# A change to a kernel

A Trainium2 kernel in raw Bass. Each change is traced through the code before it is run; then its result is given, and at the end why.

## The inputs

From the reference program:

~~~python
kernel_name = 'mk_gnn_preln_d4_gnn_r8_a6dd3f'
~~~

The reference program's inputs, by name, type and shape:

~~~text
x: float32 [6250, 64]
src: int32 [200000]
dst: int32 [200000]
edge_attr_16: float32 [200000, 16]
edge_attr_32: float32 [200000, 32]
L0_gnn_W_msg: float32 [2, 144, 128]
L0_gnn_b_msg: float32 [2, 128]
L0_gnn_W_ih: float32 [2, 192, 128]
L0_gnn_W_hh: float32 [2, 192, 64]
L0_gnn_b_ih: float32 [2, 192]
L0_gnn_b_hh: float32 [2, 192]
L1_gnn_W1: float32 [64, 128]
L1_gnn_b1: float32 [128]
L1_gnn_W2: float32 [128, 64]
L1_gnn_b2: float32 [64]
L2_gnn_W_l: float32 [64, 64]
L2_gnn_b_l: float32 [64]
L2_gnn_W_r: float32 [64, 64]
L2_gnn_W_e: float32 [16, 64]
L2_gnn_b_e: float32 [64]
L3_gnn_W1: float32 [64, 160]
L3_gnn_b1: float32 [64]
L3_gnn_W2: float32 [64, 64]
L3_gnn_b2: float32 [64]
L3_gnn_w_ih: float32 [192, 64]
L3_gnn_w_hh: float32 [192, 64]
L3_gnn_b_ih: float32 [192]
L3_gnn_b_hh: float32 [192]
~~~

## The kernel

This version passes the check below. Parts that the changes do not touch are left out, as marked.

~~~python
import concourse.bass as bass
from concourse import mybir
from contextlib import ExitStack
P = 128
N = 6250
E = 200000
H = 64
F16, F32 = 16, 32
NT = -(-N // P)
TB = 4
NB = -(-NT // TB)
NTP = NB * TB
CH = -(-E // P)
CHE = CH + 12
CHP = 13 * P
PAD_DST = 8191
GC = 6
TH = 3
GMAX = (CH + GC) * 171 >> 10
RAW = 2 * GC
# ... lines 21 to 24 left out
DW = 8
# ... lines 26 to 28 left out
WK = 7
WP = NW // WK
WC = NT * DW
GW = 2
GS = 3
GWMAX = -(-(CH + GW) // GW)
# ... lines 35 to 46 left out
ds = bass.ds
def take(eng, sem, n=1):
    eng.wait_ge(sem, n)
    eng.sem_inc(sem, -n)
def gnn(nc, D, out):
    with ExitStack() as ctx:
        def sb(name, shape, dt=f32):
            return ctx.enter_context(nc.sbuf_tensor(name, shape, dt))
        def ps(name, shape):
            return ctx.enter_context(nc.psum_tensor(name, shape, f32))
        def sem(name):
            return ctx.enter_context(nc.semaphore(name))
# ... lines 59 to 67 left out
        pair = part3(NTP, 2 * H)
        pair_flat = pair.rearrange("p t f -> p (t f)")
        auxT = part(NTP * P)[0:H, :]
        q = part3(NTP, H)
# ... lines 72 to 76 left out
        uT = part(TB * P)
        aT = part(TB * P)
        stage = part3(TB, 2 * H)
        x = sb("x", [P, NTP, H])
        x_flat = x[:, :, :].rearrange("p t f -> p (t f)")
        h = sb("h", [P, NTP, H])
# ... lines 83 to 86 left out
        deg = sb("deg", [P, NTP])
        mu = sb("mu", [P, NTP])
        rstd = sb("rstd", [P, NTP])
        dinv = sb("dinv", [P, NTP])
        rcnt = sb("rcnt", [P, NTP])
        has = sb("has", [P, NTP])
        src_i = sb("src_i", [P, CHP], i32)
        dst_f = sb("dst_f", [P, CHP])
# ... lines 95 to 99 left out
        win_tab = x_flat[0:1, 0:2 * NW].bitcast(i32).rearrange("o (w a) -> o w a", a=2)
        flag = sb("flag", [1, 4], i32)
        iota_h = sb("iota_h", [P, WC], f16)
        wbase = x_flat[:, 2 * NW:3 * NW]
# ... lines 104 to 113 stand in the diff
        zeros = sb("zeros", [P, RBLK])
        pwf = sb("pwf", [P, 2])
        pw = sb("pw", [P, 2], bf16)
        pw_i = sb("pw_i", [P, 4], i32)
        W = {k: sb("sb_" + k, list(a.shape)) for k, a in D.items() if k[0] == "w"}
# ... lines 119 to 124 left out
        cidx = scr[:, 2 * CHP:3 * CHP]
# ... lines 126 to 129 left out
        onehot = sb("onehot", [P, GC, P], bf16)
        e16r = sb("e16r", [P, GC, E16W])
        e16s = sb("e16s", [P, GC, E16W], bf16)
# ... lines 133 to 135 left out
        hi_end = 2 * NW + GS * GW * WC // 2
        oh_hi = pair_flat[:, 2 * NW:hi_end].bitcast(bf16).rearrange(
            "p (i j c) -> p i j c", i=GS, j=GW)
        oh_lo = pair_flat[:, hi_end:hi_end + GS * GW * P // 2].bitcast(bf16).rearrange(
            "p (i j c) -> p i j c", i=GS, j=GW)
        cand = sb("cand", [P, TB, H])
        dif = sb("dif", [P, TB, H])
        cand_flat = cand[:, :, :].rearrange("p t f -> p (t f)")
        dif_flat = dif[:, :, :].rearrange("p t f -> p (t f)")
# ... lines 145 to 150 left out
        last_f = sb("last_f", [P, NTP])
        cidx0 = sb("cidx0", [P, RBMAX])
        last_i = sb("last_i", [P, NTP], i32)
        lp = [0]
        def late_part(width):
            lp[0] += width
            assert lp[0] <= 2 * CHP
            return late[:, lp[0] - width:lp[0]]
        def late_part3(n, f):
            return late_part(n * f).rearrange("p (n f) -> p n f", f=f)
        def parts3(a):
            return a.bitcast(bf16).rearrange("p (n f) -> p n f", f=3 * H)
        onehotT = late_part(GC * P // 2).bitcast(bf16).rearrange("p (b e) -> p b e", b=TH)
        e32t = late_part3(TH, P)[0:2 * F32]
        gath = parts3(late_part(GC * 3 * H // 2))
        relu_s = parts3(ored_f[:, 0:GC * 3 * H // 2])
        relu_r = ored_f[:, GC * 3 * H // 2:GC * 3 * H // 2 + GC * H].rearrange("p (b f) -> p b f", b=TH)
# ... lines 168 to 174 stand in the diff
        ps_t = ps("ps_t", [P, 512])
        ps_a = ps("ps_a", [P, 512])
        ps_g = ps("ps_g", [P, TB, 256])
        ps_d = ps_g[:, :, :].rearrange("p (b c) f -> p b (c f)", b=2)
        ps_m = ps("ps_m", [P, 512])
        bank_z = [ps_z[0], ps_z[1], ps_t]
        bank_t = [ps_a[:, 0:2 * P], ps_m[:, 0:2 * P],
                  ps_g[:, 0:1, :].rearrange("p a f -> p (a f)")]
# ... lines 183 to 202 left out
        s_woh = [sem(f"s_woh{i}") for i in range(GS)]
        s_win = sem("s_win")
        s_winf = [sem("s_winf0"), sem("s_winf1")]
        s_at = [sem("s_at0"), sem("s_at1")]
        s_ast = [sem("s_ast0"), sem("s_ast1")]
        s_atf = [sem("s_atf0"), sem("s_atf1")]
        s_build = sem("s_build")
        s_al = [sem(f"s_al{j}") for j in range(4)]
        s_alf = [sem(f"s_alf{j}") for j in range(4)]
        s_or = sem("s_or")
        s_d = sem("s_d")
        s_df = sem("s_df")
# ... lines 215 to 220 left out
        s_v = sem("s_v")
# ... lines 222 to 224 left out
        s_oh = sem("s_oh")
        s_seg = [sem(f"s_seg{b}") for b in range(TH)]
# ... lines 227 to 229 left out
        s_rawf = [sem(f"s_rawf{b}") for b in range(TH)]
# ... lines 231 to 235 left out
        s_stf = sem("s_stf")
# ... lines 237 to 243 left out
        s_g = [sem(f"s_g{j}") for j in range(GC)]
        s_gf = [sem(f"s_gf{b}") for b in range(TH)]
        s_acc = sem("s_acc")
        s_accf = sem("s_accf")
        s_et = [sem(f"s_et{b}") for b in range(TH)]
        s_etf = [sem(f"s_etf{b}") for b in range(TH)]
        s_tr = sem("s_tr")
        s_ohT = sem("s_ohT")
        s_z = sem("s_z")
        s_r1 = sem("s_r1")
        s_rl = sem("s_rl")
# ... lines 255 to 265 stand in the diff
        def upper(a):
            return a.bitcast(bf16).rearrange("p n (f w) -> p n f w", w=2)[:, :, :, 1]
        def bc(ap2, n):
            return ap2.unsqueeze(2).broadcast_to([ap2.shape[0], ap2.shape[1], n])
        def first_chunk(eng, lo, g, size=GC, last=CH + GC - 1):
            return nc.s_assert_within(eng.snap(lo + g * size), 0, last, skip_runtime_bounds_check_because=
                                      "the last group starts at or below this chunk")
        def thirds(eng, ng, new, fin, lo=None, fin_first=False):
            def group(g, first):
                c = g if lo is None else first_chunk(eng, lo, g)
                for b in range(TH):
                    if not fin_first:
                        new(c, b)
                    if not (first and b == 0):
# ... lines 280 to 287 left out
        def load_windows(eng, t, w):
            _, vals = nc.values_load_multi_w_load_instructions(
                win_tab[0:1, ds(t * WT + w * WL, WL), :].rearrange("o w a -> o (w a)"), engines=[eng.engine],
# ... lines 291 to 295 left out
        def load_range(eng, t, which=(0, 1)):
            lim = [(0, CH - 1), (1, GMAX), (0, NT * GMAX), (1, RBMAX)]
            return [eng.value_load(tile_tab[0:1, ds(t, 1), k], min_val=lim[k][0], max_val=lim[k][1]) for k in which]
# ... lines 299 to 306 left out
        def _(sp):
# ... lines 308 to 310 left out
            for k in consts:
                sp.dma_start(W[k][:, :], D[k]).then_inc(s_load, 16)
# ... lines 313 to 328 left out
            def store(t, b):
                take(sp, s_at[b])
                sp.dma_start(a_dram[ds(t, 1), :, :].rearrange("o p c -> p (o c)"), amat_w[b]).then_inc(s_ast[b], 16)
            def stored(b):
                take(sp, s_ast[b], 16)
                sp.sem_inc(s_atf[b], 1)
# ... lines 335 to 342 left out
            def load_tile(t, b):
                take(sp, s_alf[b])
                sp.dma_start(amat_w[b], a_dram[ds(t, 1), :, :].rearrange("o p c -> p (o c)")).then_inc(s_al[b], 16)
# ... lines 346 to 350 left out
            def write_table():
                sp.dma_start(table.rearrange("(t p) f -> p t f", p=P), hsp[:, :, :]).then_inc(s_tw, 16)
                take(sp, s_tw, 16)
                sp.sem_inc(s_twd, 1)
# ... lines 355 to 369 left out
            with sp.Fori(0, NT) as t:
                lo, ng = load_range(sp, t)
                with sp.Fori(0, ng) as g:
                    c = first_chunk(sp, lo, g)
                    for b in range(TH):
                        take(sp, s_etf[b])
                        sp.dma_start(e32t[:, b, :], D["e32c"][ds((c + 2 * b) * F32, 2 * F32), :]).then_inc(s_et[b], 16)
            take(sp, s_out)
            sp.dma_start(out, x[:, :, :].rearrange("p t f -> p (t f)")).then_inc(s_load, 16)
# ... lines 379 to 385 stand in the diff
            pool.sem_inc(s_df, 1)
            pool.iota(pcol_i[:, :], [[0, 1]], base=0, channel_multiplier=1)
            pool.iota(cidx_i, [[1, CHP]], base=1, channel_multiplier=0)
            pool.iota(rkey_i.rearrange("p (k o) -> p k o", o=2), [[P, RBLK // 2], [0, 2]], base=1, channel_multiplier=0)
            pool.memset(ident[:, :], 0.0).then_inc(s_pool, 1)
            take(pool, s_pool)
            pool.affine_select(out=ident[:, :], in_=ident[:, :], compare_op=ALU.not_equal, fill=1.0,
                               base=0, pattern=[[-1, P]], channel_multiplier=1)
            pool.memset(ident_h[:, :], 0.0).then_inc(s_pool, 1)
# ... lines 395 to 401 stand in the diff
            pool.memset(ones_c[:, :], 1.0)
            pool.memset(flag[:, :], 0)
            pool.memset(lohi[:, :], 0.0).then_inc(s_cst, 1)
# ... lines 405 to 409 left out
            pool.sem_inc(s_lgd, 1)
            take(pool, s_tab)
            def spread():
                take(pool, s_twd)
                with pool.Fori(0, NT) as t:
                    lo, ng = load_range(pool, t)
                    with pool.Fori(0, ng) as g:
                        c = first_chunk(pool, lo, g)
                        for b in range(TH):
                            take(pool, s_gf[b])
                            pool.tensor_copy(idx_st[:, 2 * b:2 * b + 2], src_i[:, ds(c + 2 * b, 2)]).then_inc(s_idx, 1)
# ... lines 421 to 432 left out
        def _(act):
            def norm():
                take(act, s_sq)
# ... lines 436 to 458 stand in the diff
                    if i == 0:
                        take(act, s_sp1)
                    act.activation(parts[:, t0:t1, 0:H], rows[:, t0:t1, :], ACT.Copy, scale=scale).then_inc(s_sp2, 1)
# ... lines 462 to 468 left out
            with act.Fori(0, NT) as t:
                (ng,) = load_range(act, t, (1,))
                take(act, s_rawz)
                with act.Fori(0, ng) as g:
                    for b in range(TH):
                        take(act, s_raw)
                        act.copy(raw[:, ds(g * RAW + b * (RAW // TH), RAW // TH)],
                                 bank_z[b][:, 0:RAW // TH]).then_inc(s_rawf[b], 1)
# ... lines 477 to 480 left out
            def build_tile(b):
                take(act, s_atf[b])
                for w in range(WT):
                    take(act, s_win)
                    act.activation(amat[b][:, :, w * DW:(w + 1) * DW],
                                   ps_z[w % 2][:, 0:WC].rearrange("p (s d) -> p s d", d=DW), ACT.Copy,
                                   scale=1.0 / SCALE, saturate=False).then_inc(s_winf[w % 2], 1)
                act.drain().then_inc(s_at[b], 1)
            with act.Fori(0, NT // 2) as i:
                build_tile(0)
                build_tile(1)
# ... lines 492 to 498 stand in the diff
            split(hsp, h, q, SCALE)
# ... lines 500 to 519 stand in the diff
                take(act, s_tr)
                act.copy(onehotT[:, b, :], bank_t[b]).then_inc(s_ohT, 1)
            def fin(b):
                take(act, s_z)
                act.sem_inc(s_gf[b], 1)
                act.activation(relu_s[:, 2 * b:2 * b + 2, 0:H],
                               bank_z[b][:, 0:2 * H].rearrange("p (j f) -> p j f", j=2), ACT.Relu).then_inc(s_r1, 1)
# ... lines 527 to 531 left out
        def _(pe):
            zero64 = zrow[0:1, 0:H]
            def spread(k, edge_net=False):
                total = pe.value_load(tile_tab[0:1, NT:NT + 1, 2], min_val=0, max_val=NT * GMAX)
                first = pe.snap(total * k * big)
                with pe.Fori(0, NT) as t:
                    ng, before = load_range(pe, t, (1, 2))
                    take(pe, s_accf)
                    pe.matmul(ps_acc[:, 0:3 * H], zrow_h[0:1, 0:P], zrow_h[0:1, 0:3 * H], start=True, stop=False)
                    def add(g):
                        landed = pe.snap((first + before + g + 1) * 16)
                        for b in range(TH):
                            for j in (2 * b, 2 * b + 1):
                                take(pe, s_oh)
                                pe.wait_ge(s_g[j], landed)
                                m = pe.matmul(ps_acc[:, 0:3 * H], onehot[:, j, :], gath[:, j, :], start=False, stop=False)
                            m.then_inc(s_seg[b], 1)
                    def new(g, b):
                        landed = pe.snap((first + before + g + 1) * 16)
                        z = bank_z[b][:, 0:2 * H]
                        for i in range(2):
                            take(pe, s_oh)
                            m = pe.matmul(bank_t[b][:, i * P:(i + 1) * P], onehot[:, 2 * b + i, :], ident_h[:, :],
# ... lines 555 to 557 left out
                        pe.matmul(z, e32t[:, b, :], W["w_e3"][:, :], start=True, stop=False).then_inc(s_etf[b], 1)
                        take(pe, s_ohT)
                        for i in range(2):
                            for p in range(3):
                                pe.matmul(z[:, i * H:(i + 1) * H], onehotT[:, b, i * P:(i + 1) * P],
                                          qsp[:, ds(t, 1), p * H:(p + 1) * H], start=False, stop=False)
# ... lines 564 to 569 left out
                    def fin(b):
                        take(pe, s_rl)
                        for j in (2 * b, 2 * b + 1):
                            m = pe.matmul(ps_acc[:, 0:3 * H], onehot[:, j, :], relu_s[:, j, :], start=False, stop=False)
                        m.then_inc(s_seg[b], 1)
                    if edge_net:
                        thirds(pe, ng, new, fin)
                    else:
                        with pe.Fori(0, ng) as g:
                            add(g)
                    pe.matmul(ps_acc[:, 0:3 * H], zrow_h[0:1, 0:P], zrow_h[0:1, 0:3 * H],
                              start=False, stop=True).then_inc(s_acc, 1)
            def front(u, hh):
                take(pe, s_stg)
                if u:
                    for j in range(TB):
# ... lines 586 to 607 stand in the diff
                    take(pe, s_al[b], 16)
                    take(pe, s_df)
                    for i in range(NT):
                        last = pe.matmul(ps_d[:, b % 2, 0:3 * H], amat[b][:, i, :], hsp[:, i, :],
                                         start=(i == 0), stop=(i == NT - 1))
                    last.then_inc(s_d, 1)
# ... lines 614 to 617 left out
            def build_tile(t):
                with pe.Fori(0, WT // WL) as w:
                    for i, _, _, ng in load_windows(pe, t, w):
                        take(pe, s_winf[i])
                        def group(first):
                            u = i if first else 2
                            for j in range(GW):
                                take(pe, s_wsem)
                                pe.matmul(ps_z[i][:, 0:WC], oh_lo[:, u, j, :], oh_hi[:, u, j, :],
                                          start=first and j == 0, stop=False).then_inc(s_woh[u], 1)
# ... lines 628 to 631 left out
                        pe.matmul(ps_z[i][:, 0:1], zrow_h[0:1, 0:P], zrow_h[:, 0:1], start=False,
# ... lines 633 to 635 left out
            with pe.Fori(0, NT) as t:
                lo, ng = load_range(pe, t)
                take(pe, s_stf)
                pe.matmul(ps_m[:, 0:E16W], zrow_h[0:1, 0:P], zrow_h[0:1, 0:E16W], start=True, stop=False)
                with pe.Fori(0, ng) as g:
                    c = first_chunk(pe, lo, g)
                    for b in range(TH):
                        take(pe, s_rawf[b])
                        for i in range(2):
                            j = 2 * b + i
                            take(pe, s_oh)
                            if i:
                                take(pe, s_e3)
                            m = pe.matmul(bank_z[b][:, 2 * i:2 * i + 2], onehot[:, j, :], pw[:, :], start=True, stop=True)
                            if i:
                                m.then_inc(s_raw, 1)
                        for i in range(2):
                            j = 2 * b + i
                            for part_of in (upper(e16a[:, ds(c + j, 1), :]), upper(e16r[:, j:j + 1, :]), e16s[:, j:j + 1, :]):
                                m = pe.matmul(ps_m[:, 0:E16W], onehot[:, j, :], part_of, start=False, stop=False)
                        m.then_inc(s_seg[b], 1)
                pe.matmul(ps_m[:, 0:E16W], zrow_h[0:1, 0:P], zrow_h[0:1, 0:E16W], start=False, stop=True).then_inc(s_st, 1)
            take(pe, s_build)
            with pe.Fori(0, NT) as t:
# ... lines 660 to 665 stand in the diff
            pe.matmul(ps_m[0:1, 0:1], ones_c[:, :], lohi[:, 7:8], start=True, stop=True).then_inc(s_flag1, 1)
            take(pe, s_flag)
            big = pe.value_load(flag[0:1, 0:1], min_val=0, max_val=1)
            with pe.If(big):
# ... lines 670 to 672 left out
                with pe.If(big):
                    spread(k)
                with pe.Else():
                    dense()
# ... lines 677 to 705 stand in the diff
        @block.vector
        def _(v):
            def link(ins):
                ins.then_inc(s_v, 1)
                take(v, s_v)
            def block_of(buf, b):
                return buf[:, ds(b * TB, TB), :]
            def norm():
                link(v.reduce_sum(mu[:, :], x[:, :, :], AX))
                link(v.tensor_scalar(mu[:, :], mu[:, :], 1.0 / H, None, ALU.mult))
                v.tensor_tensor(pair[:, :, H:], x[:, :, :], bc(mu[:, :], H), ALU.subtract).then_inc(s_sq, 1)
                take(v, s_sqd)
                link(v.reduce_sum(rstd[:, :], pair[:, :, 0:H], AX))
                link(v.tensor_scalar(rstd[:, :], rstd[:, :], 1.0 / H, EPS, ALU.mult, ALU.add))
                v.reciprocal(rstd[:, :], rstd[:, :]).then_inc(s_sq, 1)
                take(v, s_sqd)
# ... lines 722 to 733 stand in the diff
                    take(v, s_r1)
                    link(v.scalar_tensor_tensor(out=rest, in0=bank_z[b][:, 0:2 * H].rearrange("p (j f) -> p j f", j=2),
                                                scalar=0.0, in1=relu_s[:, j, 0:H], op0=ALU.max, op1=ALU.subtract))
                    link(v.tensor_copy(relu_s[:, j, H:2 * H], rest))
                    v.tensor_tensor(relu_s[:, j, 2 * H:], rest, relu_s[:, j, H:2 * H], ALU.subtract).then_inc(s_rl, 1)
                with v.Fori(0, NT) as t:
# ... lines 740 to 748 stand in the diff
                        with v.Fori(0, ng) as g:
                            c = first_chunk(v, lo, g)
                            for b in range(TH):
                                new(c, b)
                    take(v, s_acc)
                    link(v.tensor_reduce(pair[:, ds(t, 1), 0:H],
                                         ps_acc[:, 0:3 * H].rearrange("p (k f) -> p f k", k=3), AX, ALU.add))
# ... lines 756 to 776 stand in the diff
                    take(v, s_sp2)
                    v.scalar_tensor_tensor(out=rest[:, t0:t1, :], in0=rows[:, t0:t1, :], scalar=scale,
                                           in1=parts[:, t0:t1, 0:H], op0=ALU.mult, op1=ALU.subtract).then_inc(s_sp1, 1)
                for t0, t1 in SPLIT:
                    take(v, s_sp2)
                    v.tensor_tensor(rest[:, t0:t1, :], rest[:, t0:t1, :], parts[:, t0:t1, H:2 * H],
                                    ALU.subtract).then_inc(s_sp1, 1)
                for _ in SPLIT:
                    take(v, s_sp2)
            def dense(check=False):
                v.sem_inc(s_hsp, 1)
                def tile(t, b):
# ... lines 789 to 792 left out
                    v.sem_inc(s_alf[b], 1)
                    link(v.tensor_reduce(pair[:, ds(t, 1), 0:H],
                                         ps_d[:, b % 2, 0:3 * H].rearrange("p (k f) -> p f k", k=3), AX, ALU.add))
                    v.sem_inc(s_df, 1)
# ... lines 797 to 800 left out
            def build_tile(t):
                with v.Fori(0, WT // WL) as w:
                    for i, k, lo, ng in load_windows(v, t, w):
                        def group(g, u):
                            c = first_chunk(v, lo, g, GW, CHP - GW)
                            take(v, s_woh[u], GW)
                            v.tensor_scalar(rel[:, u, 0:GW], key[:, ds(c, GW)], wbase[:, ds(t * WT + w * WL + k, 1)],
                                            None, ALU.add).then_inc(s_v, 1)
                            for j in range(GW):
                                v.tensor_scalar(oh_lo[:, u, j, :], iota_h[:, 0:P],
                                                src_lo[:, ds(c + j, 1)], None, ALU.is_equal)
                            take(v, s_v)
                            for j in range(GW):
                                v.tensor_scalar(oh_hi[:, u, j, :], iota_h[:, :], rel[:, u, j:j + 1], None,
                                                ALU.is_equal).then_inc(s_wsem, 1)
# ... lines 816 to 818 left out
                                group(g, 2)
            v.wait_ge(s_cst, 1)
            v.wait_ge(s_load, 16 * n_load)
# ... lines 822 to 828 stand in the diff
            link(v.tensor_copy(dst_f[:, :], dst_i))
            v.tensor_reduce(mm13[:, 0, :], dst_cm.rearrange("p (k e) -> p k e", e=P), AX, ALU.min)
            v.tensor_reduce(mm13[:, 1, :], dst_cm.rearrange("p (k e) -> p k e", e=P), AX, ALU.max).then_inc(s_mm, 1)
            sh = cpick.bitcast(i32)
            link(v.tensor_scalar(sh, dst_i, 3, None, ALU.logical_shift_right))
            link(v.tensor_scalar(src_lo, sh, float(WC), None, ALU.mult))
            link(v.tensor_scalar(sh, dst_i, DW - 1, None, ALU.bitwise_and))
            link(v.tensor_tensor(src_lo, src_lo, sh, ALU.add))
            link(v.tensor_scalar(sh, src_i[:, :], 7, None, ALU.logical_shift_right))
            link(v.tensor_scalar(cidx_f, sh, float(DW), None, ALU.mult))
            link(v.tensor_tensor(key, src_lo, cidx_f, ALU.add))
# ... lines 840 to 844 left out
            link(v.tensor_scalar(lohi[:, 5:6], pcol[:, :], float(P // 2 - 1), None, ALU.add))
            link(v.tensor_copy(pw_i[:, 3:4], lohi[:, 5:6]))
            link(v.tensor_scalar(pw_i[:, 1:2], pw_i[:, 3:4], 23, None, ALU.logical_shift_left))
            link(v.tensor_tensor(pwf[:, 1:2], pw_i[:, 1:2].bitcast(f32), lohi[:, 4:5], ALU.mult))
            link(v.tensor_tensor(pwf[:, 0:1], pw_i[:, 1:2].bitcast(f32), pwf[:, 1:2], ALU.subtract))
            v.tensor_copy(pw[:, :], pwf[:, :]).then_inc(s_cst2, 1)
            link(v.tensor_scalar(lohi[:, 2:3], pcol[:, :], float(P), None, ALU.mult))
            link(v.tensor_scalar(lohi[:, 3:4], lohi[:, 2:3], float(P - 1), None, ALU.add))
            for k in range(WK):
                last = v.tensor_scalar(wedge[:, 0, k:k + 1], pcol[:, :], float(WK * DW), float(k * DW), ALU.mult, ALU.add)
            link(last)
            link(v.tensor_scalar(wedge[:, 1, :], wedge[:, 0, :], float(DW - 1), None, ALU.add))
            v.wait_ge(s_mmb, 32)
            for k in range(WK):
                link(v.scalar_tensor_tensor(out=cpick, in0=cmin, scalar=wedge[:, 1, k:k + 1], in1=cidx,
                                            op0=ALU.is_le, op1=ALU.mult))
                link(v.reduce_max(wlohi[:, k, 1:2], cpick, AX))
            link(v.scalar_tensor_tensor(out=cpick, in0=cmin, scalar=lohi[:, 3:4], in1=cidx,
                                        op0=ALU.is_le, op1=ALU.mult))
            link(v.reduce_max(lohi[:, 1:2], cpick, AX))
            link(v.tensor_scalar(cidx, cidx, -1.0, float(CHP + 1), ALU.mult, ALU.add))
            for k in range(WK):
                link(v.scalar_tensor_tensor(out=cpick, in0=cmax, scalar=wedge[:, 0, k:k + 1], in1=cidx,
                                            op0=ALU.is_ge, op1=ALU.mult))
                link(v.reduce_max(wlohi[:, k, 0:1], cpick, AX))
            link(v.tensor_scalar(wlohi[:, :, 0], wlohi[:, :, 0], -1.0, float(CHP), ALU.mult, ALU.add))
            v.tensor_scalar(wlohi[:, :, 0], wlohi[:, :, 0], float(CH - 1), None, ALU.min).then_inc(s_wl, 1)
            link(v.scalar_tensor_tensor(out=cpick, in0=cmax, scalar=lohi[:, 2:3], in1=cidx,
                                        op0=ALU.is_ge, op1=ALU.mult))
            link(v.reduce_max(lohi[:, 0:1], cpick, AX))
            link(v.tensor_scalar(lohi[:, 0:1], lohi[:, 0:1], -1.0, float(CHP), ALU.mult, ALU.add))
            v.tensor_scalar(lohi[:, 0:1], lohi[:, 0:1], float(CH - 1), None, ALU.min).then_inc(s_lh, 1)
            v.wait_ge(s_lhr, 16)
            link(v.tensor_tensor(rowf[:, 2, :], rowp[:, :, 1], rowp[:, :, 0], ALU.subtract))
            link(v.tensor_scalar(rowf[:, 2, :], rowf[:, 2, :], 1.0, float(GC - 1), ALU.max, ALU.add))
            link(v.tensor_scalar(rowf[:, 2, :], rowf[:, 2, :], 171.0, None, ALU.mult))
# ... lines 881 to 883 left out
            link(v.tensor_scalar(rowf[:, 3, :], rowf[:, 2, :], float(RBG - 1), None, ALU.add))
# ... lines 885 to 887 left out
            link(v.tensor_tensor_scan(rowf[:, 3, :], rowf[:, 2, :], rowf[:, 1, :], 0.0, ALU.add, ALU.add))
            link(v.memset(tile_tab[:, :, :], 0))
            link(v.tensor_scalar(cidx, cidx, float(-P), float(P * CHP), ALU.mult, ALU.add))
# ... lines 891 to 894 left out
            v.sem_inc(s_tab, 4)
            link(v.memset(aux[:, :, :], 0.0))
            v.wait_ge(s_e16, 16)
            with v.Fori(0, NT) as t:
                lo, ng, nr = load_range(v, t, (0, 1, 3))
                with v.Fori(0, nr) as r:
                    link(v.tensor_copy(raw[:, ds(r * RBLK, RBLK)], zeros[:, :]))
                v.sem_inc(s_rawz, 1)
                with v.Fori(0, ng) as g:
                    c = first_chunk(v, lo, g)
# ... lines 905 to 917 stand in the diff
                link(v.memset(rmax[:, 0:1], 0.0))
                with v.Fori(0, nr) as r:
                    link(v.tensor_scalar(rkey_i, raw[:, ds(r * RBLK, RBLK)].bitcast(i32), 23, None,
                                         ALU.logical_shift_right))
                    link(v.tensor_copy(rexp, rkey_i))
                    link(v.scalar_tensor_tensor(out=rsel, in0=rexp, scalar=cidx0[:, ds(r, 1)], in1=rkey,
                                                op0=ALU.add, op1=ALU.add))
                    link(v.scalar_tensor_tensor(out=rsel, in0=rexp, scalar=1.0,
                                                in1=rsel, op0=ALU.is_ge, op1=ALU.mult))
                    link(v.reduce_max(rmax[:, 1:2], rsel, AX))
                    link(v.tensor_tensor(rmax[:, 0:1], rmax[:, 0:1], rmax[:, 1:2], ALU.max))
                link(v.tensor_scalar(last_f[:, ds(t, 1)], rmax[:, 0:1], cidx[:, ds(lo, 1)], float(-(P // 2)),
                                     ALU.add, ALU.add))
            v.sem_inc(s_st2, 1)
            link(v.tensor_copy(deg[:, :], aux[:, :, F16]))
            link(v.tensor_scalar(dinv[:, :], deg[:, :], 1.0, None, ALU.add))
# ... lines 934 to 939 left out
            link(v.tensor_tensor(last_f[:, :], last_f[:, :], has[:, :], ALU.mult))
            link(v.tensor_scalar(last_f[:, :], last_f[:, :], 0.0, float(E - 1), ALU.max, ALU.min))
            link(v.tensor_copy(last_i[:, :], last_f[:, :]))
            v.sem_inc(s_last, 1)
            v.wait_ge(s_wlr, 16)
            rw = roww.rearrange("o (w a) -> o w a", a=2)
            link(v.tensor_tensor(rw[:, :, 1], rw[:, :, 1], rw[:, :, 0], ALU.subtract))
            link(v.tensor_scalar(rw[:, :, 1], rw[:, :, 1], 1.0, float(GW - 1), ALU.max, ALU.add))
            link(v.tensor_copy(win_tab[:, :, :], rw))
            link(v.tensor_scalar(win_tab[:, :, 1], win_tab[:, :, 1], 1, None, ALU.arith_shift_right))
# ... lines 950 to 955 stand in the diff
            link(v.memset(aux[:, :, 49:50], 1.0))
            with v.Fori(0, NB) as b:
                v.tensor_copy(hstage[:, :, :], block_of(aux, b)).then_inc(s_stg, 1)
# ... lines 959 to 962 left out
            v.sem_inc(s_hrdy, 1)
# ... lines 964 to 969 left out
            link(v.tensor_scalar(flag[0:1, 0:1], ps_m[0:1, 0:1], 1.0, None, ALU.min))
            v.sem_inc(s_flag, 4)
            big = v.value_load(flag[0:1, 0:1], min_val=0, max_val=1)
            def in_sums():
                split(hsp, h, q, SCALE)
                v.sem_inc(s_hrdy, 1)
# ... lines 976 to 981 left out
            for k in range(2):
                if k == 1:
                    in_sums()
                link(v.tensor_tensor(pair[:, :, H:], h[:, :, :], bc(deg[:, :], H), ALU.mult))
                gru(k)
            norm()
            link(v.tensor_tensor(h[:, :, :], h[:, :, :], bc(dinv[:, :], H), ALU.mult))
# ... lines 989 to 998 stand in the diff
            link(v.tensor_tensor(x[:, :, :], x[:, :, :], pair[:, :, 0:H], ALU.add))
            link(v.tensor_tensor(x[:, :, :], x[:, :, :],
                                 W["w_b2r"][:, :].unsqueeze(1).broadcast_to([P, NTP, H]), ALU.add))
            norm()
# ... lines 1003 to 1012 stand in the diff
                take(v, s_gt)
                v.tensor_copy(block_of(q, b), ps_g[:, :, H:2 * H])
                link(v.tensor_copy(pair[:, ds(b * TB, TB), H:], ps_g[:, :, 0:H]))
            split(hsp, pair[:, :, H:], pair[:, :, 0:H])
            v.sem_inc(s_hrdy, 1)
            split(qsp, q, pair[:, :, 0:H])
            spread(True)
            gru(2)
            v.sem_inc(s_out, 1)
def kernel(**inputs):
# ... lines 1023 to 1025 left out
    I = {k: np.asarray(a) for k, a in inputs.items()}
# ... lines 1027 to 1030 left out
    def put(shape, *parts):
        full = np.zeros(shape, np.float32)
        for r, c, a in parts:
            full[r:r + a.shape[0], c:c + a.shape[1]] = a
        return full
    xp = np.zeros((NTP * P, H), np.float32)
    xp[:N] = I["x"]
    src, dst = edges(I["src"], 0), edges(I["dst"], PAD_DST)
    e16p = np.ones((CHE, P, E16W), np.float32)
    e16p[:, :, :F16] = edges(I["edge_attr_16"], 0).reshape(CHP, P, F16)[:CHE]
    A = {
        "x_nm": xp.reshape(NTP, P, H).transpose(1, 0, 2).reshape(P, NTP * H),
        "srcT": src.reshape(CHP, P).T, "dstT": dst.reshape(CHP, P).T, "dst_lin": dst,
        "e16": I["edge_attr_16"],
        "e16p": e16p.transpose(1, 0, 2).reshape(P, CHE * E16W),
# ... lines 1046 to 1054 stand in the diff
        A[f"w_x{k}"] = put((H, P), (0, 0, w[2 * H:]), (F16, 0, b[None]))
        gates(k, I["L0_gnn_W_ih"][k], I["L0_gnn_W_hh"][k], I["L0_gnn_b_ih"][k], I["L0_gnn_b_hh"][k])
    A["w_c1"] = put((P, P), (0, 0, I["L1_gnn_W1"]))
    A["w_b1c"] = I["L1_gnn_b1"][:, None]
    A["w_c2"] = I["L1_gnn_W2"]
    A["w_b2r"] = np.broadcast_to(I["L1_gnn_b2"], (P, H))
# ... lines 1061 to 1068 stand in the diff
    gates(2, I["L3_gnn_w_ih"], I["L3_gnn_w_hh"], I["L3_gnn_b_ih"], I["L3_gnn_b_hh"])
    A = {k: np.ascontiguousarray(a) for k, a in A.items()}
    nc = bacc.Bacc("TRN2", target_bir_lowering=False, num_devices=1)
    D = {k: nc.dram_tensor("in_" + k, a.shape, mybir.dt.from_np(a.dtype), kind="ExternalInput").ap()
         for k, a in A.items()}
    out = nc.dram_tensor("out_nm", (P, NTP * H), f32, kind="ExternalOutput").ap()
    gnn(nc, D, out)
    r = run_bass_kernel_spmd(nc, [{"in_" + k: a for k, a in A.items()}], core_ids=[0])
    got = r.results[0]["out_nm"].reshape(P, NTP, H).transpose(1, 0, 2).reshape(NTP * P, H)
    return np.ascontiguousarray(got[:N])
~~~

## The check

Each version is built for the chip and then run in the instruction-level simulator with its race detector on. The run must end, and the outputs must be finite and agree with the reference within bounds. A version can fail by a data race, a semaphore race, a deadlock, NaN or inf, wrong values, a read of memory that it has not written, or a refusal by the build. The simulator fills memory that was never written with NaN and refuses most reads of bytes that still belong to an earlier tile.

## Change 1, to the kernel above

~~~diff
--- before.py
+++ after.py
@@ -104,10 +104,9 @@
         pcol_i = sb("pcol_i", [P, 1], i32)
         pcol = sb("pcol", [P, 1])
         tbase = sb("tbase", [P, NTP])
-        rel = sb("rel", [P, GS, GC])
+        rel = sb("rel", [P, GS, GW])
         ident = sb("ident", [P, P])
         ident_h = sb("ident_h", [P, P], bf16)
-        ones2 = sb("ones2", [2, P])
         ones_c = sb("ones_c", [P, 1])
         zrow = sb("zrow", [1, P])
         zrow_h = sb("zrow_h", [1, WC], bf16)
@@ -168,7 +167,7 @@
         qsp = parts3(arena[:, q_end:q_end + NT * 3 * H // 2])
         idx_st = sb("idx_st", [P, GC], i32)
         hstage = late_part3(TB, H)
-        hT = late_part(TB * P)[0:H, :]
+        hT = late_part(TB * P)[0:H + 2, :]
         rz = late_part3(TB, 2 * H)
         ps_acc = ps("ps_acc", [P, 512])
         ps_z = [ps("ps_z0", [P, 512]), ps("ps_z1", [P, 512])]
@@ -255,11 +254,15 @@
         s_auxT = sem("s_auxT")
         s_stg = sem("s_stg")
         s_tp = sem("s_tp")
+        s_stgf = sem("s_stgf")
         s_uT = sem("s_uT")
+        s_hT = sem("s_hT")
         s_a = sem("s_a")
         s_aT = sem("s_aT")
         s_gt = sem("s_gt")
+        s_gtf = sem("s_gtf")
         s_rz = sem("s_rz")
+        s_rzf = sem("s_rzf")
         s_cd = sem("s_cd")
         s_th = sem("s_th")
         s_out = sem("s_out")
@@ -379,7 +382,7 @@
             sp.wait_ge(s_load, 16 * (n_load + 1))
         @block.gpsimd
         def _(pool):
-            for s in (*s_rawf, s_stf, s_accf, s_df, *s_gf, *s_seg, *s_etf, *s_woh, *s_winf, *s_atf, *s_alf):
+            for s in (s_gtf, s_rzf, *s_rawf, s_stf, s_accf, s_df, *s_gf, *s_seg, *s_etf, *s_woh, *s_winf, *s_atf, *s_alf):
                 pool.sem_inc(s, 1)
             for s in s_woh:
                 pool.sem_inc(s, GW - 1)
@@ -395,7 +398,6 @@
             take(pool, s_pool)
             pool.affine_select(out=ident_h[:, :], in_=ident_h[:, :], compare_op=ALU.not_equal, fill=1.0,
                                base=0, pattern=[[-1, P]], channel_multiplier=1)
-            pool.memset(ones2[:, :], 1.0)
             pool.memset(zrow[:, :], 0.0)
             pool.memset(zeros[:, :], 0.0)
             pool.memset(zrow_h[:, :], 0.0)
@@ -436,23 +438,37 @@
                 act.activation(pair[:, :, 0:H], pair[:, :, H:], ACT.Square).then_inc(s_sqd, 1)
                 take(act, s_sq)
                 act.activation(rstd[:, :], rstd[:, :], ACT.Sqrt).then_inc(s_sqd, 1)
-            def front(u, hh):
+            def copy_uT():
                 take(act, s_tp)
-                if u:
-                    last = act.copy(uT[:, :], ps_t[:, :])
-                if hh:
-                    last = act.copy(hT[:, :], ps_a[0:H, :])
-                last.then_inc(s_uT, 1)
+                act.sem_inc(s_stgf, 1)
+                act.copy(uT[:, :], ps_t[:, :]).then_inc(s_uT, 1)
+            def copy_hT():
+                act.copy(hT[0:H, :], ps_m[0:H, :]).then_inc(s_hT, 1)
+            def nodes(first, last):
+                copy_uT()
+                if last:
+                    copy_hT()
+                with act.Fori(0, NB - 1):
+                    take(act, s_a)
+                    first()
+                    copy_uT()
+                    if last:
+                        last(copy_hT)
+                take(act, s_a)
+                first()
+                if last:
+                    last(lambda: None)
             def gru():
                 act.preload_act_table(ACT.Sigmoid)
-                with act.Fori(0, NB) as b:
-                    front(True, True)
-                    take(act, s_a)
-                    act.copy(aT[:, :], ps_a[:, :]).then_inc(s_aT, 1)
+                def last(then):
                     take(act, s_gt)
-                    act.activation(rz[:, :, :], ps_g[:, :, 0:2 * H], ACT.Sigmoid).then_inc(s_rz, 1)
+                    then()
+                    take(act, s_rzf)
+                    act.activation(rz[:, :, :], ps_g[:, :, H:3 * H], ACT.Sigmoid).then_inc(s_rz, 1)
                     take(act, s_cd)
+                    act.sem_inc(s_gtf, 1)
                     act.activation(cand[:, :, :], cand[:, :, :], ACT.Tanh).then_inc(s_th, 1)
+                nodes(lambda: act.copy(aT[:, :], ps_a[:, :]).then_inc(s_aT, 1), last)
             def split(parts, rows, rest, scale=1.0):
                 for i in range(len(SPLIT)):
                     t0, t1 = SPLIT[i]
@@ -492,7 +508,7 @@
             build_tile(0)
             with act.Fori(0, NB) as b:
                 take(act, s_tp)
-                act.copy(auxT[:, ds(b * (TB * P), TB * P)], ps_a[0:H, :]).then_inc(s_uT, 1)
+                act.copy(auxT[:, ds(b * (TB * P), TB * P)], ps_m[0:H, :]).then_inc(s_hT, 1)
             norm()
             split(hsp, h, q, SCALE)
             gru()
@@ -500,20 +516,15 @@
             gru()
             norm()
             split(hsp, h, q, SCALE)
-            with act.Fori(0, NB) as b:
-                front(True, False)
-                take(act, s_a)
-                act.activation(aT[:, :], ps_a[:, :], ACT.Relu, bias=W["w_b1c"][:, 0:1]).then_inc(s_aT, 1)
+            nodes(lambda: act.activation(aT[:, :], ps_a[:, :], ACT.Relu, bias=W["w_b1c"][:, 0:1]).then_inc(s_aT, 1), None)
             split(hsp, h, q, SCALE)
             norm()
             split(hsp, h, q, SCALE)
-            with act.Fori(0, NB) as b:
-                front(True, False)
-                take(act, s_a)
-                act.copy(aT[0:H, :], ps_a[0:H, :]).then_inc(s_aT, 1)
+            nodes(lambda: act.copy(aT[0:H, :], ps_a[0:H, :]).then_inc(s_aT, 1), None)
             norm()
             with act.Fori(0, NB) as b:
-                front(False, True)
+                take(act, s_tp)
+                copy_hT()
             split(hsp, pair[:, :, H:], pair[:, :, 0:H])
             split(qsp, q, pair[:, :, 0:H])
             def new(b):
@@ -586,22 +597,34 @@
                         last = pe.transpose(ps_t[:, j * P:(j + 1) * P], stage[:, j, :], ident[:, :])
                 if hh:
                     for j in range(TB):
-                        last = pe.transpose(ps_a[0:H, j * P:(j + 1) * P], hstage[:, j, :], ident[:, :])
+                        last = pe.transpose(ps_m[0:H, j * P:(j + 1) * P], hstage[:, j, :], ident[:, :])
                 last.then_inc(s_tp, 1)
-                take(pe, s_uT)
+            def nodes(first, second, hh=False):
+                def block_products(b, more):
+                    take(pe, s_uT)
+                    first(b).then_inc(s_a, 1)
+                    if hh:
+                        take(pe, s_hT)
+                    if more:
+                        front(True, hh)
+                    take(pe, s_aT)
+                    take(pe, s_gtf)
+                    for j in range(TB):
+                        last = second(j, slice(j * P, (j + 1) * P))
+                    last.then_inc(s_gt, 1)
+                front(True, hh)
+                with pe.Fori(0, NB - 1) as b:
+                    block_products(b, True)
+                block_products(NB - 1, False)
             def gru(k):
-                with pe.Fori(0, NB) as b:
-                    front(True, True)
+                def first(b):
                     pe.matmul(ps_a[:, :], W[f"w_a{k}"][:, :], uT[:, :], start=True, stop=False)
-                    pe.matmul(ps_a[:, :], W[f"w_x{k}"][:, :], auxT[:, ds(b * (TB * P), TB * P)],
-                              start=False, stop=True).then_inc(s_a, 1)
-                    take(pe, s_aT)
-                    for j in range(TB):
-                        col = slice(j * P, (j + 1) * P)
-                        pe.matmul(ps_g[:, j, :], aT[:, col], W[f"w_i{k}"][:, :], start=True, stop=False)
-                        pe.matmul(ps_g[:, j, :], hT[:, col], W[f"w_h{k}"][:, :], start=False, stop=False)
-                        last = pe.matmul(ps_g[:, j, :], ones2[:, :], W[f"w_b{k}"][:, :], start=False, stop=True)
-                    last.then_inc(s_gt, 1)
+                    return pe.matmul(ps_a[:, :], W[f"w_x{k}"][:, :], auxT[:, ds(b * (TB * P), TB * P)],
+                                     start=False, stop=True)
+                def second(j, col):
+                    pe.matmul(ps_g[:, j, :], hT[:, col], W[f"w_h{k}"][:, :], start=True, stop=False)
+                    return pe.matmul(ps_g[:, j, 0:3 * H], aT[:, col], W[f"w_i{k}"][:, :], start=False, stop=True)
+                nodes(first, second, hh=True)
             def dense():
                 take(pe, s_hsp)
                 def tile(b):
@@ -660,6 +683,7 @@
                 build_tile(t)
             with pe.Fori(0, NB) as b:
                 front(False, True)
+                take(pe, s_hT)
                 pe.sem_inc(s_auxT, 1)
             dense()
             take(pe, s_or)
@@ -677,29 +701,19 @@
             in_sums(1)
             gru(1)
             in_sums(2)
-            with pe.Fori(0, NB) as b:
-                front(True, False)
-                pe.matmul(ps_a[:, :], W["w_c1"][:, :], uT[:, :], start=True, stop=True).then_inc(s_a, 1)
-                take(pe, s_aT)
-                for j in range(TB):
-                    last = pe.matmul(ps_g[:, j, 0:H], aT[:, j * P:(j + 1) * P], W["w_c2"][:, :], start=True, stop=True)
-                last.then_inc(s_gt, 1)
+            nodes(lambda b: pe.matmul(ps_a[:, :], W["w_c1"][:, :], uT[:, :], start=True, stop=True),
+                  lambda j, col: pe.matmul(ps_g[:, j, 0:H], aT[:, col], W["w_c2"][:, :], start=True, stop=True))
             in_sums(3)
             in_sums(4)
-            with pe.Fori(0, NB) as b:
-                front(True, False)
+            def mean(b):
                 pe.matmul(ps_a[:, :], W["w_l"][:, :], uT[:, :], start=True, stop=False)
-                pe.matmul(ps_a[:, :], W["w_le"][:, :], auxT[:, ds(b * (TB * P), TB * P)],
-                          start=False, stop=True).then_inc(s_a, 1)
-                take(pe, s_aT)
-                for j in range(TB):
-                    last = pe.transpose(ps_g[:, j, 0:H], aT[0:H, j * P:(j + 1) * P], ident[0:H, 0:H])
-                last.then_inc(s_gt, 1)
+                return pe.matmul(ps_a[:, :], W["w_le"][:, :], auxT[:, ds(b * (TB * P), TB * P)], start=False, stop=True)
+            nodes(mean, lambda j, col: pe.transpose(ps_g[:, j, 0:H], aT[0:H, col], ident[0:H, 0:H]))
             with pe.Fori(0, NB) as b:
                 front(False, True)
+                take(pe, s_hT)
                 for j in range(TB):
-                    pe.matmul(ps_g[:, j, 0:P], hT[:, j * P:(j + 1) * P], W["w_pq"][:, :], start=True, stop=False)
-                    last = pe.matmul(ps_g[:, j, 0:P], ones2[0:1, :], W["w_bq"][:, :], start=False, stop=True)
+                    last = pe.matmul(ps_g[:, j, 0:P], hT[:, j * P:(j + 1) * P], W["w_pq"][:, :], start=True, stop=True)
                 last.then_inc(s_gt, 1)
             spread(5, True)
             gru(2)
@@ -722,12 +736,9 @@
                 link(v.scalar_tensor_tensor(out=h[:, :, :], in0=pair[:, :, H:], scalar=0.0,
                                             in1=bc(rstd[:, :], H), op0=ALU.max, op1=ALU.mult))
                 link(v.memset(pair[:, NT:, 0:H], 0.0))
-            def make_onehot(j):
-                v.tensor_scalar(onehot[:, j, :], iota_h[:, 0:P], rel[:, 0, j:j + 1], None,
-                                ALU.is_equal).then_inc(s_oh, 1)
-            def relative(c, t, b):
-                link(v.tensor_scalar(rel[:, 0, 2 * b:2 * b + 2], dst_f[:, ds(c + 2 * b, 2)], tbase[:, ds(t, 1)], None,
-                                     ALU.add))
+            def make_onehot(c, t, j):
+                v.tensor_scalar(onehot[:, j, :], iota_h[:, 0:P], tbase[:, ds(t, 1)], dst_f[:, ds(c + j, 1)],
+                                ALU.add, ALU.is_equal).then_inc(s_oh, 1)
             def spread(edge_net=False):
                 def fin(b):
                     rest, j = relu_r[:, b, :].rearrange("p (j f) -> p j f", j=2), slice(2 * b, 2 * b + 2)
@@ -740,9 +751,8 @@
                     lo, ng = load_range(v, t)
                     def new(c, b):
                         take(v, s_seg[b])
-                        relative(c, t, b)
-                        make_onehot(2 * b)
-                        make_onehot(2 * b + 1)
+                        make_onehot(c, t, 2 * b)
+                        make_onehot(c, t, 2 * b + 1)
                     if edge_net:
                         thirds(v, ng, new, fin, lo)
                     else:
@@ -756,21 +766,34 @@
                     v.sem_inc(s_accf, 1)
                 if not edge_net:
                     link(v.tensor_scalar(pair[:, 0:NT, 0:H], pair[:, 0:NT, 0:H], 1.0 / SCALE, None, ALU.mult))
+            def nodes(update, hh=False):
+                def put(b):
+                    v.tensor_copy(stage[:, :, :], block_of(pair, b)).then_inc(s_v if hh else s_stg, 1)
+                    if hh:
+                        v.tensor_copy(hstage[:, :, :], block_of(h, b)).then_inc(s_stg, 1)
+                        take(v, s_v)
+                put(0)
+                with v.Fori(0, NB - 1) as b:
+                    take(v, s_stgf)
+                    put(b + 1)
+                    update(b)
+                take(v, s_stgf)
+                update(NB - 1)
             def gru(k):
-                with v.Fori(0, NB) as b:
-                    v.tensor_copy(stage[:, :, :], block_of(pair, b))
-                    v.tensor_copy(hstage[:, :, :], block_of(h, b)).then_inc(s_stg, 1)
+                def update(b):
                     take(v, s_rz)
                     link(v.tensor_tensor(cand[:, :, :], rz[:, :, 0:H], ps_g[:, :, 3 * H:], ALU.mult))
-                    v.tensor_tensor(cand[:, :, :], cand[:, :, :], ps_g[:, :, 2 * H:3 * H], ALU.add).then_inc(s_cd, 1)
+                    v.tensor_tensor(cand[:, :, :], cand[:, :, :], ps_g[:, :, 0:H], ALU.add).then_inc(s_cd, 1)
                     take(v, s_th)
-                    link(v.tensor_tensor(dif[:, :, :], hstage[:, :, :], cand[:, :, :], ALU.subtract))
+                    link(v.tensor_tensor(dif[:, :, :], block_of(h, b), cand[:, :, :], ALU.subtract))
                     link(v.tensor_tensor(dif[:, :, :], dif[:, :, :], rz[:, :, H:], ALU.mult))
+                    v.sem_inc(s_rzf, 1)
                     if k == 0:
                         link(v.tensor_tensor(block_of(h, b), dif[:, :, :], cand[:, :, :], ALU.add))
                     else:
                         link(v.tensor_tensor(dif[:, :, :], dif[:, :, :], cand[:, :, :], ALU.add))
                         link(v.tensor_tensor(block_of(x, b), block_of(x, b), dif[:, :, :], ALU.add))
+                nodes(update, hh=True)
             def split(parts, rows, rest, scale=1.0):
                 v.sem_inc(s_sp1, 1)
                 for t0, t1 in SPLIT:
@@ -822,7 +845,7 @@
             link(v.tensor_copy(cidx, cidx_i))
             v.tensor_scalar(iota_h[:, :], cidx[:, 0:WC], -1.0, None, ALU.add)
             v.tensor_scalar(wbase, cidx[:, 0:NW], float(-WC), float(WC), ALU.mult, ALU.add)
-            v.tensor_scalar(tbase[:, :], cidx[:, 0:NTP], float(-P), float(P), ALU.mult, ALU.add)
+            v.tensor_scalar(tbase[:, :], cidx[:, 0:NTP], float(P), float(-P), ALU.mult, ALU.add)
             v.tensor_scalar(cidx0[:, :], cidx[:, 0:RBMAX], float(P * GC * RBG), float(-P * GC * RBG), ALU.mult, ALU.add)
             v.tensor_copy(pcol[:, :], pcol_i[:, :])
             v.tensor_copy(rkey, rkey_i)
@@ -905,13 +928,12 @@
                     for b in range(TH):
                         j, features = slice(2 * b, 2 * b + 2), e16a[:, ds(c + 2 * b, 2), :]
                         take(v, s_seg[b])
-                        relative(c, t, b)
                         v.tensor_tensor(e16r[:, j, :], features, upper(features), ALU.subtract).then_inc(s_v, 1)
-                        make_onehot(2 * b)
+                        make_onehot(c, t, 2 * b)
                         take(v, s_v)
                         v.tensor_tensor(e16s[:, j, :], e16r[:, j, :], upper(e16r[:, j, :]),
                                         ALU.subtract).then_inc(s_e3, 1)
-                        make_onehot(2 * b + 1)
+                        make_onehot(c, t, 2 * b + 1)
                 take(v, s_st)
                 v.tensor_copy(aux[:, ds(t, 1), 0:E16W], ps_m[:, 0:E16W]).then_inc(s_stf, 1)
                 take(v, s_rawc)
@@ -950,6 +972,7 @@
             v.sem_inc(s_build, 1)
             with v.Fori(0, NT) as t:
                 build_tile(t)
+            v.memset(hT[H:H + 2, :], 1.0)
             take(v, s_lgd)
             link(v.tensor_tensor(aux[:, :, 32:32 + F16], q[:, :, 0:F16], bc(has[:, :], F16), ALU.mult))
             link(v.tensor_copy(aux[:, :, 48:49], has[:, :].unsqueeze(2)))
@@ -989,10 +1012,11 @@
             in_sums()
             link(v.tensor_tensor(pair[:, :, 0:H], pair[:, :, 0:H], h[:, :, :], ALU.add))
             link(v.tensor_tensor(pair[:, :, 0:H], pair[:, :, 0:H], bc(dinv[:, :], H), ALU.mult))
-            with v.Fori(0, NB) as b:
-                v.tensor_copy(stage[:, :, :], block_of(pair, b)).then_inc(s_stg, 1)
+            def scaled(b):
                 take(v, s_gt)
                 link(v.tensor_tensor(block_of(h, b), ps_g[:, :, 0:H], bc(dinv[:, ds(b * TB, TB)], H), ALU.mult))
+                v.sem_inc(s_gtf, 1)
+            nodes(scaled)
             in_sums()
             link(v.tensor_tensor(pair[:, :, 0:H], pair[:, :, 0:H], h[:, :, :], ALU.add))
             link(v.tensor_tensor(pair[:, :, 0:H], pair[:, :, 0:H], bc(dinv[:, :], H), ALU.mult))
@@ -1003,10 +1027,11 @@
             in_sums()
             link(v.tensor_copy(pair[:, :, H:], h[:, :, :]))
             link(v.tensor_tensor(pair[:, :, 0:H], pair[:, :, 0:H], bc(rcnt[:, :], H), ALU.mult))
-            with v.Fori(0, NB) as b:
-                v.tensor_copy(stage[:, :, :], block_of(pair, b)).then_inc(s_stg, 1)
+            def added(b):
                 take(v, s_gt)
                 link(v.tensor_tensor(block_of(x, b), block_of(x, b), ps_g[:, :, 0:H], ALU.add))
+                v.sem_inc(s_gtf, 1)
+            nodes(added)
             norm()
             with v.Fori(0, NB) as b:
                 v.tensor_copy(hstage[:, :, :], block_of(h, b)).then_inc(s_stg, 1)
@@ -1046,9 +1071,10 @@
         "e32c": edges(I["edge_attr_32"], 0).reshape(CHP, P, F32).transpose(0, 2, 1).reshape(CHP * F32, P),
     }
     def gates(k, w_ih, w_hh, b_ih, b_hh):
-        A[f"w_i{k}"] = put((P, 4 * H), (0, 0, w_ih.T))
-        A[f"w_h{k}"] = put((H, 4 * H), (0, 0, w_hh.T[:, :2 * H]), (0, 3 * H, w_hh.T[:, 2 * H:]))
-        A[f"w_b{k}"] = put((2, 4 * H), (0, 0, b_ih[None]), (1, 0, b_hh[None, :2 * H]), (1, 3 * H, b_hh[None, 2 * H:]))
+        wi, wh = w_ih.T, w_hh.T
+        A[f"w_i{k}"] = put((P, 3 * H), (0, 0, wi[:, 2 * H:]), (0, H, wi[:, :2 * H]))
+        A[f"w_h{k}"] = put((H + 2, 4 * H), (0, H, wh), (H, 0, b_ih[None, 2 * H:]), (H, H, b_ih[None, :2 * H]),
+                           (H + 1, H, b_hh[None]))
     for k in range(2):
         w, b = I["L0_gnn_W_msg"][k], I["L0_gnn_b_msg"][k]
         A[f"w_a{k}"] = put((P, P), (0, 0, w[H:2 * H]), (H, 0, w[:H]))
@@ -1061,8 +1087,7 @@
     A["w_l"] = put((P, P), (0, 0, I["L2_gnn_W_l"]), (H, 0, I["L2_gnn_W_r"]))
     A["w_le"] = put((H, P), (32, 0, I["L2_gnn_W_e"]), (48, 0, I["L2_gnn_b_e"][None]), (49, 0, I["L2_gnn_b_l"][None]))
     w1 = I["L3_gnn_W1"].T
-    A["w_pq"] = put((H, P), (0, 0, w1[:H]), (0, H, w1[H:2 * H]))
-    A["w_bq"] = put((1, P), (0, H, I["L3_gnn_b1"][None]))
+    A["w_pq"] = put((H + 2, P), (0, 0, w1[:H]), (0, H, w1[H:2 * H]), (H, H, I["L3_gnn_b1"][None]))
     A["w_e3"] = put((2 * F32, P), (0, 0, w1[2 * H:]), (F32, H, w1[2 * H:]))
     A["w_a2"] = put((P, P), (0, 0, I["L3_gnn_W2"].T))
     A["w_x2"] = put((H, P), (F16, 0, I["L3_gnn_b2"][None]))
~~~

### Trace

Step 1. Hunks in order.
- `rel` shrinks to `[P, GS, GW]`; `ones2` goes.
- `hT` grows from 64 to 66 partitions, same columns.
- New semaphores `s_stgf`, `s_hT`, `s_gtf`, `s_rzf`; the pool presets `s_gtf` and `s_rzf` to 1.
- The `ones2` memset goes.
- ScalarE: `front` becomes `copy_uT`, `copy_hT`, `nodes`; `gru` reads `ps_g[:, :, H:3 * H]`; the `auxT` copy reads `ps_m`.
- TensorE: `hstage` transposes go to `ps_m`; `nodes` issues block b+1's transposes before block b's second product; bias products go; the auxT and pq loops take `s_hT`.
- VectorE: `make_onehot` takes two pointer scalars; `relative` goes; `nodes` stages block b+1 before updating b; `tbase` changes sign; `hT[H:H + 2]` is set to 1.
- Host: `w_i` is (128,192), `w_h` is (66,256), `w_pq` is (66,128); `w_b`, `w_bq` go.

Step 2. `rel`. The remaining printed uses are `rel[:, u, 0:GW]` and `rel[:, u, j:j + 1]` with u at most 2, j at most 1. They fit. Space only falls.

Step 3. One-hot. `tbase` is now 128·cidx − 128, with `cidx` starting at 1, so column t holds 128t. The instruction tests iota + 128t == dst. For t = 48, iota 127 gives 6271, exact in the engine's fp32; padding 8191 never matches. Both scalars are fp32, and the Trainium skill (VectorE scalar operands) requires two [P, 1] scalars to share a dtype. Index c + j reaches at most 1568 + 5 = 1573, below 1664. No other printed line reads `tbase`; left-out lines are not guessed at.

Step 4. Does losing the `link` in `relative` uncover a hazard? `dst_f` and `tbase` were written long before, with links and waits between. `onehot[:, j]` is rewritten after `take(v, s_seg[b])`. In the statistics loop `e16r` still has `then_inc(s_v, 1)` and `take(v, s_v)` before `e16s` reads it. `s_oh` still gets two increments a third. No hazard is uncovered.

Step 5. Staging in `gru`, first trip. VectorE `put(0)`: stage copy (`s_v`), hstage copy (`s_stg`), `take(v, s_v)`. TensorE `front` takes `s_stg`, transposes to `ps_t` and `ps_m`, increments `s_tp`. ScalarE takes `s_tp`, adds 1 to `s_stgf`, copies `uT` (`s_uT`) and `hT` (`s_hT`). VectorE takes `s_stgf` and runs `put(1)`. Both transposes have completed by then, so `stage` and `hstage` are free. `dif` now reads `block_of(h, b)`, so `hstage` holding block 1 does no harm. For k == 0, `update(0)` writes h block 0 while `put(1)` read block 1: disjoint.

Step 6. TensorE block 0: takes `s_uT`, products into `ps_a` (`s_a`), takes `s_hT`, then `front` for block 1. It overwrites `ps_t` and `ps_m`; `s_uT` and `s_hT` mean ScalarE has finished reading both. Then `s_aT`, `s_gtf` (preset 1), and the products into `ps_g`, `s_gt`. ScalarE meanwhile: `take(act, s_a)`, `aT`, then `copy_uT` for block 1, whose old `uT` reader finished at `s_a`. `copy_hT` for block 1 comes as `then()`, after `take(act, s_gt)`, so the products reading the old `hT` are complete.

Step 7. Can `ps_g` be overwritten early? `last` takes `s_rzf`, writes `rz` (`s_rz`); VectorE reads `ps_g` twice and increments `s_cd` on the second read; ScalarE takes `s_cd` and only then increments `s_gtf`. The sigmoid's own read finished before `s_rz`. The bank is clear. `rz` itself is protected by `v.sem_inc(s_rzf, 1)`, placed after the linked read of `rz[:, :, H:]`.

Step 8. Middle trip, b = 5, for a cycle. TensorE's `front` for block 6 needs `put(6)`, which needs `update(4)` done and `s_stgf` for block 5. `update(4)` needs `s_rz`, `s_th` of block 4, which follow `s_gt` of block 4, already issued. `s_hT` for block 5 also follows that `s_gt`, and TensorE waits for it only in block 5. ScalarE waits for `s_tp` of block 6 after `aT` of block 5. No wait turns back on itself.

Step 9. Last trip and counts, NB = 13. TensorE runs 12 trips with `more` and one without: 13 fronts, 13 `s_gt`. VectorE: 13 puts, 13 takes of `s_stgf`. ScalarE: 13 `copy_uT`, and `copy_hT` 1 + 12; the final `then` is empty. `s_gtf` and `s_rzf` each end at 1, ready for the next call. Each increment for block b+1 depends on the take for block b, so no count reaches two.

Step 10. The two calls with `last` None lack ScalarE's `s_gt` wait. Can `aT` be rewritten while the second product reads it? ScalarE rewrites `aT` after `s_a` of block b+1; that matmul stands behind block b's second products on TensorE. The Trainium skill (TensorE, Part 3) states that matmuls start and complete in program order, so `s_a` covers them. `s_gtf` is incremented by VectorE after the linked read. `s_hT` is neither taken nor incremented there. Hence these are ordered too.

Step 11. Ownership of `s_gtf` passes from ScalarE to VectorE between phases. The leftover 1 is taken by TensorE before the product whose `s_gt` lets VectorE increment. Waits stay unambiguous.

Step 12. Arithmetic. `w_h` columns 0:64 carry only b_in, 64:192 the r and z weights with both biases, 192:256 h_n with b_hn. `w_i` puts n in 0:64 and r, z in 64:192. The sigmoid on H:3H gives r and z; the candidate is r·ps_g[3H:] + ps_g[0:H]. It agrees with a GRU. `w_pq` row 64 carries b1 at columns 64:128, row 65 is zero; this replaces `w_bq`.

Step 13. PSUM group. `start=True` covers 256 columns, the closing matmul only 192. Are columns 192:256 good? They were overwritten by the first matmul; the stop flag has no observable effect on hardware per the Trainium skill (PSUM), and accumulation acts element by element. j = 1 clears the bank's bits only after j = 0 has finished its pair. Values stand.

Step 14. Who writes `hT` rows 64 and 65? `v.memset(hT[H:H + 2, :], 1.0)`, after the window builds and before VectorE's first `s_stg` that leads to a reader. Start partition 64, two partitions, a legal VectorE write. ScalarE writes only 0:64. `late_part` pieces are disjoint, so `gath`, `rz`, `onehotT` do not overwrite them. What else lies under `late` is in left-out lines; `hstage`, in the same buffer, is written shortly after in the printed code. If `key` or `src_lo` lies there, its last reads are earlier VectorE instructions, and whether a wait stands behind them is not traced.

Step 15. Other `ps_m` users. The statistics products are copied out long before the aux loop. The flag product is read by VectorE before any later `s_stg`. `bank_t[1]` in the edge network is drained through `s_ohT` before `gru(2)`. In the aux and pq loops `take(pe, s_hT)` precedes the next transposes. In pq, VectorE's next `s_stg` follows its linked `ps_g` reads. All are ordered.

Step 16. Weighing. No fault was met. The riskiest new access is `copy_hT` overwriting `hT` one block ahead, closed by `take(act, s_gt)` before `then()`; next is the ones rows in `late`, closed by the memset and the disjoint `late_part` pieces. The residual doubt is the aliasing in left-out lines. The forecast is a pass.

Verdict before the run: it passes the check (chance of passing: 85 in 100).

### Result

The version passed the check.

## Why change 1 passed

A near version failed with a data race:

~~~text
PsumBankConflict: PSUM bank conflict (core 0): PE WRITE(ps_z0) and the earlier Activation READ(ps_z0) both use PSUM bank 1, partitions 0-31, and nothing orders them: the earlier instruction is Activation instruction #1645 and engine PE is only synchronized with Activation instructions through #1644.
Prior Instruction I-1175 : ACT Activation out=[dt.float8e4@arena_set+66672:[[107100, 128], [128, 49], [1, 8]]] in=[dt.float32@ps_z0_set:[[512, 128], [1, 392]], 0, 0.125, 0] func=ActivationFunctionType.Copy  update:S[s_winf0]++1
[cut]
~~~

From that version to this one:

~~~diff
--- before.py
+++ after.py
@@ -444,5 +444,5 @@
                 act.copy(uT[:, :], ps_t[:, :]).then_inc(s_uT, 1)
             def copy_hT():
-                act.copy(hT[0:H, :], ps_z[0][0:H, :]).then_inc(s_hT, 1)
+                act.copy(hT[0:H, :], ps_m[0:H, :]).then_inc(s_hT, 1)
             def nodes(first, last):
                 copy_uT()
@@ -509,5 +509,5 @@
             with act.Fori(0, NB) as b:
                 take(act, s_tp)
-                act.copy(auxT[:, ds(b * (TB * P), TB * P)], ps_z[0][0:H, :]).then_inc(s_hT, 1)
+                act.copy(auxT[:, ds(b * (TB * P), TB * P)], ps_m[0:H, :]).then_inc(s_hT, 1)
             norm()
             split(hsp, h, q, SCALE)
@@ -598,5 +598,5 @@
                 if hh:
                     for j in range(TB):
-                        last = pe.transpose(ps_z[0][0:H, j * P:(j + 1) * P], hstage[:, j, :], ident[:, :])
+                        last = pe.transpose(ps_m[0:H, j * P:(j + 1) * P], hstage[:, j, :], ident[:, :])
                 last.then_inc(s_tp, 1)
             def nodes(first, second, hh=False):
~~~

The easiest place to break is the bank that receives the `hstage` transposes, first used in the `front(False, True)` loop right after the window builds. This version writes `ps_m[0:H, ...]`. Before that loop, the last reader of `ps_m` in the printed code is VectorE's `v.tensor_copy(aux[:, ds(t, 1), 0:E16W], ps_m[:, 0:E16W])`. VectorE later makes linked reads of `aux` and only then increments `s_build` and `s_stg`, which TensorE takes before it transposes.

The near version wrote `ps_z[0]`. Instruction I-1175 is ScalarE's window copy out of `ps_z0`, with `S[s_winf0]++1`. TensorE takes `s_winf[i]` only before the next window in that bank, so nothing takes the last increment. `take(pe, s_stg)` comes from VectorE, which does not wait for that copy. Hence TensorE is known to follow ScalarE only through #1644, while the read is #1645. The message does not print the TensorE instruction; the first auxT transpose is the likely one.

The deciding rule is in the message, and the PSUM page agrees: two engines on one bank and quadrant must be ordered. Afterwards, in the auxT, `gru` and pq loops, `take(pe, s_hT)` orders each next block's transposes into `ps_m` behind ScalarE's copy. A collision of the near version on a chip is not run.

The trace in hindsight. Step 15 decided the place that the near version shows to be fragile, but briefly: "copied out long before the aux loop" gives no line; the order comes from VectorE's linked reads of `aux` before `s_build` and `s_stg`. Its `take(pe, s_hT)` covers later trips.

The counts hold when redone: NT = 49, NB = 13, 13 fronts, `copy_hT` 1 + 12, largest one-hot index 1568 + 5 = 1573 below 1664, and 6144 + 127 = 6271.

Steps 3 and 14 rest partly on left-out lines: other uses of `tbase` and what else aliases `late`. The pass settles both for the simulator on the paths that ran. Step 16 ranked `hT` as the riskiest access and did not weigh the choice of transpose bank.

To carry over. When a change moves a TensorE output to another PSUM bank, find the last reader of that bank in the phase before and the wait TensorE takes behind it. A bank-free semaphore that is taken only before the next use in its own loop leaves the last read unordered for a new user, unless another chain of waits or a barrier orders that user behind the read.
